# A change to a kernel

A Trainium2 kernel in raw Bass. Each change is traced through the code before it is run; then its result is given, and at the end why.

## The inputs

From the reference program:

~~~python
kernel_name = 'mk_gps_d2_gnn_r32_e562d3'
~~~

The reference program's inputs, by name, type and shape:

~~~text
x: float32 [625, 256]
src: int32 [20000]
dst: int32 [20000]
L0_gnn_W_l: float32 [256, 256]
L0_gnn_W_r: float32 [256, 256]
L0_gnn_att: float32 [4, 64]
L0_gnn_bias: float32 [256]
L0_gnn_gamma: float32 [256]
L0_gnn_beta: float32 [256]
L0_mix_ln1_g: float32 [256]
L0_mix_ln1_b: float32 [256]
L0_mix_Wx: float32 [256, 256]
L0_mix_bx: float32 [256]
L0_mix_Wq: float32 [32, 4]
L0_mix_Wk: float32 [32, 4]
L0_mix_Wv: float32 [32, 32]
L0_mix_Wo: float32 [256, 256]
L0_mix_bo: float32 [256]
L0_mix_ln2_g: float32 [256]
L0_mix_ln2_b: float32 [256]
L0_mix_W1: float32 [256, 1024]
L0_mix_b1: float32 [1024]
L0_mix_W2: float32 [1024, 256]
L0_mix_b2: float32 [256]
L0_ffn_gate_w: float32 [256, 16]
L0_ffn_gate_b: float32 [16]
L0_ffn_w1: float32 [16, 256, 512]
L0_ffn_w2: float32 [16, 256, 512]
L0_ffn_w3: float32 [16, 512, 256]
L1_gnn_Wq: float32 [256, 256]
L1_gnn_bq: float32 [256]
L1_gnn_Wk: float32 [256, 256]
L1_gnn_bk: float32 [256]
L1_gnn_Wv: float32 [256, 256]
L1_gnn_bv: float32 [256]
L1_gnn_Wskip: float32 [256, 256]
L1_gnn_bskip: float32 [256]
L1_gnn_Wgate: float32 [1, 768]
L1_gnn_bgate: float32 [1]
L1_gnn_ln_w: float32 [256]
L1_gnn_ln_b: float32 [256]
L1_gnn_prelu_a: float32 []
L1_mix_kln_weight: float32 [8, 1, 32]
L1_mix_kln_bias: float32 [8, 1, 32]
L1_mix_vln_weight: float32 [8, 1, 32]
L1_mix_vln_bias: float32 [8, 1, 32]
L1_ffn_ln1_w: float32 [256]
L1_ffn_ln2_w: float32 [256]
L1_ffn_wq: float32 [256, 256]
L1_ffn_wk: float32 [128, 256]
L1_ffn_wv: float32 [128, 256]
L1_ffn_wo: float32 [256, 256]
L1_ffn_router_w: float32 [8, 256]
L1_ffn_w1: float32 [8, 682, 256]
L1_ffn_w2: float32 [8, 256, 682]
L1_ffn_w3: float32 [8, 682, 256]
~~~

## The kernel

This version passes the check below. Parts that the changes do not touch are left out, as marked.

~~~python
from contextlib import ExitStack
import numpy as np
import concourse.bass as bass
from concourse import mybir
ALU = mybir.AluOpType
ACT = mybir.ActivationFunctionType
AX = mybir.AxisListType
F32 = mybir.dt.float32
BF16 = mybir.dt.bfloat16
F32R = mybir.dt.float32r
FP16 = mybir.dt.float16
I32 = mybir.dt.int32
U32 = mybir.dt.uint32
N, D, E = 625, 256, 20000
P, T = 125, 5
K2 = D // 128
CHUNKS = [(0, 375, (0, 1, 2)), (375, 250, (3, 4))]
H = 4
# ... lines 19 to 21 left out
NG = EC // G
NBLK = 8
DH = D // NBLK
KR = 4
# ... lines 26 to 29 left out
BANKS = 8
SINGLE = 0
NC = N
LOWEST = -3e38
VW = 96
LATE = 12
# ... lines 36 to 45 left out
HALF = (N + 1) // 2
CW = HALF + 1
DW = 628
STEP = 5120
SEG = 4
assert 2 * SEG * G * P < STEP and STEP * SEG * G * P < 2 ** 24 and N - HALF <= HALF
# ... lines 52 to 66 left out
for _layer in WCOLS:
    _at = 0
    for _n, _c in _layer:
        WOFF[_n] = (_at, _c)
        _at += _c
    W_SIZES.append(_at)
PARTS = (slice(0, 112), slice(112, P))
SLOTS = 128
FOLDS = 5
NBLK0 = (2 * N - NE0) // SLOTS + NE0
HT0, HT1 = 128, 128
TILES0 = [(m, min(HT0, HID0 - m * HT0)) for m in range((HID0 + HT0 - 1) // HT0)]
TILES1 = [(m, min(HT1, HID1 - m * HT1)) for m in range((HID1 + HT1 - 1) // HT1)]
UNITS0 = [TILES0]
UNITS1 = [TILES1[:4], TILES1[4:]]
NBLK1 = (2 * N - NE1) // SLOTS + NE1
ROWS_BEFORE = [8 * LATE * G + 16 * (NG - LATE)] * 2 + [8 * (NG - LATE)] * 2
def after(eng, sem, value):
    if not (isinstance(value, int) and value <= 0):
        eng.wait_ge(sem, value)
# ... lines 87 to 99 left out
    before = 16 * SINGLE * G * (1 - which) + 8 * (j - SINGLE * G + odd * (1 - 2 * which))
    return g * (8 * G) + before
class Chain:
    def __init__(self, eng, sem, base=0):
        self.eng, self.sem, self.base, self.n = eng, sem, base, 0
    def note(self, ins):
        self.n += 1
        return ins.then_inc(self.sem, 1)
    def fence(self):
        self.eng.wait_ge(self.sem, self.base + self.n)
    def link(self, ins):
        self.note(ins)
        self.fence()
ARENA = 18436
def build(nc, x_in, src_in, dst_in, rows_in, vec0_in, vec1_in, fb_in, w0_in, w1_in, w2_in, mixw_in, exp0_in,
          exp0o_in, exp1_in, exp1o_in, exp1r_in, rope_in, out):
    ctx = ExitStack()
    with ctx:
        sems = {}
        def sem(name):
            if name not in sems:
                sems[name] = ctx.enter_context(nc.semaphore(name))
            return sems[name]
        def sb(name, shape, dt=F32):
            return ctx.enter_context(nc.sbuf_tensor(name, shape, dt))
        xl_tab = nc.dram_tensor("xl_tab", [N, D], F32).ap()
        row_tab = [nc.dram_tensor(f"row_tab{i}", [N, D], F32).ap() for i in range(2)]
        slot_y = nc.dram_tensor("slot_y", [NBLK0 * SLOTS, D], F32).ap()
        pair_scores = [nc.dram_tensor(f"pair_scores{i}", [N * NC, H], F32).ap() for i in range(2)]
# ... lines 129 to 134 left out
        lower = sb("lower", [P, N])
        block4 = sb("block4", [NBLK * KR, D])
        block32 = sb("block32", [128, 128])
        iota_n = sb("iota_n", [P, DW], FP16)
# ... lines 139 to 143 left out
        fa, fb_, fc, fd = (sb(n, [128, K2, N]) for n in ("fa", "fb", "fc", "fd"))
# ... lines 145 to 157 left out
        nblocks, first, upto = sb("nblocks", [P, NE0]), sb("first", [P, NE0]), sb("upto", [P, NE0])
        eprod = fd[0:P, 0, 0:NE0 * NE0].rearrange("p (a b) -> p a b", b=NE0)
        bcmp = fd[0:P, 1, 0:NBLK0 * NE0].rearrange("p (a b) -> p a b", b=NE0)
        bown = sb("bown", [P, NBLK0])
        nblocks_i, bown_i = sb("nblocks_i", [P, NE0], I32), sb("bown_i", [P, NBLK0], I32)
        slotf, sloti = sb("slotf", [P, 2, T]), sb("sloti", [P, 2, T], I32)
        before = sb("before", [P, P], BF16)
        ones16 = sb("ones16", [P, P], BF16)
        before_e = sb("before_e", [P, NE0, NE0])
        iota_b = sb("iota_b", [P, NBLK0])
        node_f = sb("node_f", [P, T])
        iota_s = sb("iota_s", [P, SLOTS], FP16)
        one16 = sb("one16", [P, 2], FP16)
        slot_rel = sb("slot_rel", [P, 2 * T])
        ids = sb("ids", [SLOTS, 4, 1], I32)
        gpart, gate = sb("gpart", [P, 3, T]), sb("gate", [P, T])
        rmx, rneg, rden, rrec = (sb(n, [P, T * H]) for n in ("rmx", "rneg", "rden", "rrec"))
        rmx_a = sb("rmx_a", [P, T * H])
        edge_ids = sb("edge_ids", [P, 3, EC], I32)
        srci, dsti, celli = (edge_ids[:, w, :] for w in range(3))
# ... lines 178 to 182 left out
        cnt = sb("cnt", [P, T, N])
        mask_words = sb("mask_words", [128, (T * N + 1) // 2])
        nmask = mask_words[0:P, :].bitcast(BF16)[:, 0:T * N].rearrange("p (t n) -> p t n", t=T)
        with nc.sbuf_tensor("arena", [128, ARENA], F32) as arena:
# ... lines 187 to 206 left out
        assert at + 2 * T * ROWS + 2 * T * D <= ARENA and at + 2 * T * G * P <= ARENA - FF // 128 * (D + N)
# ... lines 208 to 211 left out
        raw, steps_hi = (wres[0:P, k, 0:T * CW].rearrange("p (m n) -> p m n", m=T)
                         for k in range(K2))
        assert T * CW <= WOFF["gate0"][0]
        def split_buffers(segment):
            if isinstance(segment, int) and segment == NG // SEG - 1:
                return [prob_words[:, k * T * CW:(k + 1) * T * CW].rearrange("p (m n) -> p m n", m=T) for k in range(2)]
            return [raw, steps_hi]
        at = ARENA - FF // 128 * (D + N)
        w2 = arena[:, at:at + FF // 128 * D].rearrange("p (k n) -> p k n", n=D)
        at += FF // 128 * D
        mlp = arena[:, at:at + FF // 128 * N].rearrange("p (k n) -> p k n", n=N)
        assert at + FF // 128 * N <= ARENA
        sdense = arena[0:P, 0:5 * H * NC].rearrange("p (s n h) -> p s n h", s=5, h=H)
        SDENSE = [(0, 1), (2, 3), (4, 1), (3, 0), (1, 2)]
        at = 5 * H * NC
        masked, prob, probT = (arena[0:P, at + i * 3 * N:at + (i + 1) * 3 * N].rearrange("p (s n) -> p s n", s=3)
                               for i in range(3))
        assert at + 9 * N <= ARENA and 2 * T * CW <= 6 * N
        prob_words = arena[0:P, at + 3 * N:at + 9 * N]
        at = 0
        rope = arena[:, at:at + 2 * N].rearrange("p (w n) -> p w n", w=2)
        at += 2 * N
        fq = arena[:, at:at + 2 * K2 * N].rearrange("p (k w n) -> p k w n", k=K2, w=2)
        assert at + 2 * K2 * N <= 4 * H * N
# ... lines 236 to 253 left out
        sel = arena[0:P, at:at + 2 * T * SLOTS].bitcast(FP16).rearrange("p (s q n) -> p s q n", s=2, n=SLOTS)
        assert at + 2 * T * SLOTS <= ARENA
        banks = [ctx.enter_context(nc.psum_tensor(f"bank{b}", [128, 512], F32)) for b in range(BANKS)]
# ... lines 257 to 309 left out
        def _(pe):
# ... lines 311 to 359 left out
            def count_group(g, s):
                pe.wait_ge(sem("onehot"), g + 1)
                if g % SEG == 0:
                    after(pe, sem("counts_read"), g // SEG)
                count(s, range(G), g % SEG == 0).then_inc(sem("onehot_used"), 1)
            def rows_of(g, s, late, r):
# ... lines 366 to 368 left out
                after(pe, sem("z_read"), g * NP + (r + 1 - NP))
# ... lines 370 to 481 left out
            def late_group(g, b, segment):
                s = b % 2
                for r in range(NP):
                    rows_of(g, s, 1, r)
                    if r == 0:
                        pe.wait_ge(sem("onehot"), g + (1 - BEHIND))
                        if b == 0:
                            pe.wait_ge(sem("counts_read"), segment)
# ... lines 490 to 501 left out
            def attend(name, scores, v_rows, tiles_of):
# ... lines 503 to 511 left out
                def sum_v(i):
# ... lines 513 to 517 left out
                    for t in range(tiles_of(m)):
                        mm = pe.matmul(banks[b][0:P, h * 128:h * 128 + VW], probT[:, i % 3, t * P:(t + 1) * P],
# ... lines 520 to 532 left out
                        sum_v(i - 3)
                ring["n"] = BANKS
            attend("l0", None, lambda t, h: xlr[:, t, h * HD:h * HD + VW], all_tiles)
            def experts(name, nblk, units, w_in, w_out, n_out):
                nu = len(units)
                def row_nodes(b, s):
                    pe.wait_ge(sem(name + "_sel"), b + 1)
                    after(pe, sem(name + "_ids"), b)
                    mm = pe.matmul(banks[7][:, 0:2], sel[:, s, 0, :], one16[:, :], start=True, stop=True)
                    mm.then_inc(sem(name + "_nodes"), 1)
                def turn_rows(b, q):
                    pe.wait_ge(sem(f"gathered{q}"), rows_fetched(name, b, q))
                    after(pe, sem(name + "_xsT"), b)
                    for k in range(K2):
                        mm = pe.transpose(banks[0][:, k * 128:(k + 1) * 128], xs[:, q, k * 128:(k + 1) * 128],
                                          ident[:, :])
                    mm.then_inc(sem(name + "_turned"), 1)
                def hidden(b, s):
                    pe.wait_ge(sem(f"{name}_in{s}"), (b - s) * 8 + 16)
                    pe.wait_ge(sem(name + "_xsT"), b + 1)
                    for j, tiles in enumerate(units):
                        buf = j if nu == 2 else s
                        after(pe, sem(name + "_mul"), b * nu + (j - 1))
                        for q in range(2):
                            for i, (m, rows) in enumerate(tiles):
                                for k in range(K2):
                                    mm = pe.matmul(banks[1 + 2 * q + buf][0:rows, i * SLOTS:(i + 1) * SLOTS],
# ... lines 560 to 562 left out
                def output(b, s):
                    pe.wait_ge(sem(name + f"_wout{s}"), ((b - s) * 8 + 16) * n_out)
                    pe.wait_ge(sem(name + "_mul"), b * nu + nu)
                    after(pe, sem(name + "_ycopied"), b - 1)
                    flat = [x for tiles in units for x in tiles]
                    for m, rows in flat:
                        mm = pe.matmul(banks[5 + s][:, 0:D], hid[0:rows, s, m, :], w_out(s, m), start=(m == 0),
# ... lines 570 to 597 left out
            experts("e0", NBLK0, UNITS0,
# ... lines 599 to 660 left out
        def _(dve):
# ... lines 662 to 689 left out
            def rmsnorm(src, dst, weight, junk, done):
                for t in range(T):
                    own.note(v.tensor_tensor_reduce(junk[:, t, :], src[:, t, :], src[:, t, :], 1.0 / D, 0.0, ALU.mult,
                                                    ALU.add, rsum[:, t:t + 1]))
                own.fence()
                inverse_root(rstd[:, :], rsum[:, :], 1.0, 1e-6)
                for t in range(T):
                    ins = v.scalar_tensor_tensor(dst[:, t, :], src[:, t, :], rstd[:, t:t + 1], Vt(1, weight), ALU.mult,
                                                 ALU.mult)
                ins.then_inc(done, 1)
# ... lines 700 to 705 left out
            att_rows = banks[T + NP - 1][0:P, D:2 * D]
            def row_sums(r):
                return banks[T + r][0:P, 0:len(PIECES[r]) * D]
# ... lines 709 to 714 left out
            def weigh(rows):
                cells = rows.rearrange("p (g c) -> p g c", g=G)
                return v.tensor_tensor(cells, cells, att_rows.unsqueeze(1).to_broadcast([P, G, D]), ALU.mult)
# ... lines 718 to 721 left out
            def add_rows(g, *pieces):
                s = g % 2
                dve.wait_ge(sem(f"gathered{s}"), (g // 2 + 1) * (G * 16))
                for r in pieces:
                    dve.wait_ge(sem("z_made"), g * NP + (r + 1))
                    if g == 0 and r == NP - 1:
                        early.note(v.tensor_copy(att_rows, Vt(0, "att")))
                    piece = part_of(gat[:, s, 0, :], r)
                    ins = v.tensor_tensor(piece, piece, row_sums(r), ALU.add)
                    if r < NP - 1:
                        ins.then_inc(sem("z_read"), 1)
                    else:
                        early.note(ins)
            def score_rows(g):
                s = g % 2
                dve.wait_ge(sem("z_read"), g * NP + NP - 1)
                early.fence()
# ... lines 739 to 741 left out
                if g >= 2:
                    for w in range(2):
                        after(dve, sem(f"scattered{w}"), scores_written(w, g - 1, 0, g - 1))
# ... lines 745 to 750 left out
            def onehots(g, b):
                s = b % 2
                after(dve, sem("onehot_used"), g - 1)
                onehot_columns(g, s, range(G)).then_inc(sem("onehot"), 1)
            def onehot_columns(g, s, columns):
                for j in columns:
                    at = bass.ds(g * G + j, 1)
                    v.tensor_scalar(oh_dst[s][:, j, :], iota_n[:, :], dstf[:, at], None, ALU.is_equal)
                    ins = v.tensor_scalar(oh_src[s][:, j, :], iota_n[:, 0:CW], srcf[:, at], src_step[:, at],
                                          ALU.is_equal, ALU.mult)
# ... lines 761 to 780 stand in the diff
                def ready(r):
                    n = 16 * len(PIECES[r])
                    before = LATE // 2 * G * 16 if r == 0 else 0
                    dve.wait_ge(sem(f"gathered{s}" if r == 0 else f"gathered{2 + s}"),
                                g * (n // 2) + (before + n - n // 2 * (LATE + s)))
                def onehot_column(j):
                    return onehot_columns(g + (1 - BEHIND), 1 - s, (j,))
                def add_fetched(r):
                    piece = part_of(fetched, r)
                    return v.tensor_tensor(piece, piece, row_sums(r), ALU.add)
                ready(0)
                dve.wait_ge(sem("z_made"), g * NP + 1)
# ... lines 793 to 798 stand in the diff
                onehot_column(1)
                ch.fence()
                v.tensor_tensor(part_of(scored_rows, 1), fifth, row_sums(1), ALU.max).then_inc(sem("z_read"), 1)
                onehot_column(2)
                ready(2)
                dve.wait_ge(sem("z_made"), g * NP + 3)
                ch.note(add_fetched(2))
                onehot_column(3)
                dve.wait_ge(sem("z_read"), g * NP + NP - 1)
                ch.fence()
                ch.note(leaky(fetched, FETCHED))
                onehot_column(4).then_inc(sem("onehot"), 1)
                ch.fence()
                weigh(scored_rows).then_inc(sem("z_read"), 1)
                dve.wait_ge(sem("z_read"), g * NP + NP)
                for w in range(2):
                    after(dve, sem(f"scattered{w}"), scores_written(w, g - 1, 0, b - 1))
                head_sums(s, scored_rows).then_inc(sem("scored"), 1)
# ... lines 817 to 823 stand in the diff
            dve.wait_ge(sem("x_in"), 16 * len(PARTS))
            layernorm(x, xn, 1e-5, (sem("xn"), T))
            dve.wait_ge(sem("edges_in"), 32 * len(PARTS))
            own.note(v.tensor_copy(srcf[:, :], srci))
            own.note(v.tensor_copy(dstf[:, :], dsti))
            own.fence()
            own.link(v.scalar_tensor_tensor(cellf[:, :], dstf[:, :], float(NC), srcf[:, :], ALU.mult, ALU.add))
# ... lines 831 to 833 left out
            own.link(v.tensor_scalar(src_step[:, :], srcf[:, :], float(HALF), None, ALU.is_ge))
            own.link(v.scalar_tensor_tensor(srcf[:, :], src_step[:, :], -float(HALF), srcf[:, :], ALU.mult, ALU.add))
            own.note(v.tensor_scalar(src_step[:, :], src_step[:, :], float(STEP - 1), 1.0, ALU.mult, ALU.add))
# ... lines 837 to 840 left out
            dve.wait_ge(sem("iotas"), 5)
            v.tensor_scalar(node_neg[:, :], node_f[:, :], -1.0, None, ALU.mult).then_inc(sem("node_neg"), 1)
# ... lines 843 to 849 left out
            own.note(v.tensor_tensor(tb[:, :, :], xn[:, :, :], V(0, "bo"), ALU.add))
# ... lines 851 to 857 left out
            for t in range(T):
                bank, freed = got(dve, ("qv", t))
                qv = bank[0:P, 0:288].rearrange("p (h c) -> p h c", h=NBLK)
                own.note(v.tensor_copy(te[:, t, 0:32].rearrange("p (h r) -> p h r", h=NBLK), qv[:, :, 0:KR]))
# ... lines 862 to 869 left out
            own.fence()
# ... lines 871 to 873 left out
            def spread(a):
                return a.unsqueeze(3).to_broadcast([P, T, NBLK, KR])
# ... lines 876 to 945 left out
            ch = Chain(dve, sem("edge_own"), late0)
            for b in range(4):
                late_group(LATE + b, b, ch, LATE // 4 - 2)
            per = ch.n
            with dve.Fori(LATE // 4 + 1, NG // 4 - 1) as i:
                ch = Chain(dve, sem("edge_own"), i * per + (late0 + per - (LATE // 4 + 1) * per))
                for b in range(4):
                    late_group(i * 4 + b, b, ch, i - 2)
            ch = Chain(dve, sem("edge_own"), late0 + per + (NG // 4 - 1 - (LATE // 4 + 1)) * per)
            for b in range(4):
                late_group(NG - 4 + b, b, ch, NG // 4 - 3)
            for g in range(NG - BEHIND + 1, NG):
                onehots(g, g % 2)
            def merge_scores(m):
                dve.wait_ge(sem(f"sdense{m % 3}"), 32 * len(PARTS) * (m // 3 + 1))
                first, second = (sdense[:, q, :, :].rearrange("p n h -> p (n h)") for q in SDENSE[m])
                v.tensor_tensor(first, first, second, ALU.max).then_inc(sem("merged"), 1)
                dve.wait_ge(sem("merged"), m + 1)
            for segment in range(NG // SEG - 2, NG // SEG):
                take_counts(segment, own)
            dve.wait_ge(sem("counts_taken"), NG // SEG)
            for m in range(T):
                own.note(v.tensor_scalar(nmask[:, m, :], cnt[:, m, :], 0.0, -BIG, ALU.is_equal, ALU.mult))
                v.tensor_scalar(cnt[:, m, :], cnt[:, m, :], 1.0, None, ALU.max).then_inc(sem("met"), 1)
            own.fence()
            def add_logs(m):
                dve.wait_ge(sem("log_met"), m + 1)
                own.link(v.tensor_tensor(cnt[:, m, :], cnt[:, m, :], nmask[:, m, :], ALU.add))
            merge_scores(0)
            add_logs(0)
            def attend(name, take_scores, tiles_of, guard, dst, beside=None):
                def maxima(i):
# ... lines 978 to 981 left out
                    v.tensor_scalar(rneg[:, i:i + 1], rmx[:, i:i + 1], -1.0, None, ALU.mult)\
                        .then_inc(sem(name + "_max"), 1)
                def normalize(m):
# ... lines 985 to 988 left out
                    own.link(v.scalar_tensor_tensor(rrec[:, cols], rmx[:, cols], -0.5 * BIG, rrec[:, cols], ALU.is_ge,
# ... lines 990 to 992 left out
                    v.tensor_tensor(dst[:, m, :].rearrange("p (h c) -> p h c", h=H),
                                    banks[b][0:P, :].rearrange("p (h c) -> p h c", h=H)[:, :, 0:HD],
                                    rrec[:, cols].unsqueeze(2).to_broadcast([P, H, HD]), ALU.mult)\
# ... lines 996 to 1005 left out
                        beside(i)
                normalize(T - 1)
                read_out(dve, name, "agg")
            def l0_take(i, m, h):
# ... lines 1010 to 1017 stand in the diff
                    parts = chunks_upto(tiles_of(m))
                    for c, off, w, _ in parts:
                        bank, freed = got(dve, (name, "s", i, c))
                        v.tensor_tensor_reduce(
                            masked[:, i % 3, off:off + w], bank[0:P, 0:w], mask(m, off, w), scale, -3e38,
                            ALU.add, ALU.max, (rmx if c == 0 else rmx_a)[:, i:i + 1]).then_inc(freed, 1)
                    read_out(dve, name, "s", i)
                    if len(parts) == 2:
                        own.link(v.tensor_tensor(rmx[:, i:i + 1], rmx[:, i:i + 1], rmx_a[:, i:i + 1], ALU.max))
# ... lines 1027 to 1038 left out
            def route(name, gate_name, ne, nblk, bias, eps):
                for t in range(T):
                    bank, freed = got(dve, (gate_name, t))
                    if bias is None:
                        ins = v.tensor_copy(lg[:, t, 0:ne], bank[0:P, 0:ne])
                    else:
                        ins = v.tensor_tensor(lg[:, t, 0:ne], bank[0:P, 0:ne], bias, ALU.add)
                    ins.then_inc(freed, 1)
                read_out(dve, gate_name)
                wide = lambda a: a[:, :].unsqueeze(2).to_broadcast([P, T, ne])
# ... lines 1049 to 1055 left out
                for t in range(T):
                    own.note(v.max(top8[:, t, :], pr[:, t, 0:ne]))
                own.fence()
                for t in range(T):
                    own.note(v.max_index(topi[:, t, :], top8[:, t, :], pr[:, t, 0:ne]))
                own.fence()
                own.link(v.tensor_copy(topf[:, :, :], topi[:, :, :]))
                for t in range(T):
                    for j in range(2):
                        own.note(v.tensor_scalar(pick[:, j, t, :], iota_e[:, :], topf[:, t, j:j + 1], None,
                                                 ALU.is_equal))
                own.fence()
# ... lines 1068 to 1072 left out
                own.link(v.tensor_tensor(wtop[:, :, :], top8[:, :, 0:2],
                                         rinv[:, :].unsqueeze(2).to_broadcast([P, T, 2]), ALU.mult))
# ... lines 1075 to 1080 left out
                for t in range(1, T):
                    own.note(v.tensor_tensor(rank[:, t, :], rank[:, t, :], total[:, t - 1, :], ALU.add))
                    own.link(v.tensor_tensor(total[:, t, :], total[:, t, :], total[:, t - 1, :], ALU.add))
                own.link(v.tensor_scalar(nblocks_i[:, :], total[:, T - 1, :], float(SLOTS - 1), None, ALU.add))
                own.link(v.tensor_scalar(nblocks_i[:, :], nblocks_i[:, :], SLOTS.bit_length() - 1, None,
                                         ALU.logical_shift_right))
                own.link(v.tensor_copy(nblocks[:, :], nblocks_i[:, :]))
                own.link(v.tensor_tensor(eprod[:, :, :], before_e[:, :, :],
                                         nblocks[:, :].unsqueeze(1).to_broadcast([P, NE0, NE0]), ALU.mult))
                own.link(v.tensor_reduce(first[:, :], eprod[:, :, :], AX.X, ALU.add))
                own.link(v.tensor_tensor(upto[:, :], first[:, :], nblocks[:, :], ALU.add))
                own.link(v.tensor_scalar(first[:, :], first[:, :], float(SLOTS), None, ALU.mult))
                own.link(v.tensor_tensor(rank[:, :, :], rank[:, :, :],
                                         first[:, :].unsqueeze(1).to_broadcast([P, T, NE0]), ALU.add))
# ... lines 1095 to 1097 left out
                own.note(v.tensor_copy(slot_rel[:, :], slotf[:, :, :].rearrange("p j t -> p (j t)")))
                v.tensor_copy(sloti[:, :, :], slotf[:, :, :]).then_inc(sem(name + "_routed"), 1)
                own.fence()
                def owners():
                    own.link(v.tensor_tensor(bcmp[:, 0:nblk, 0:ne], iota_b[:, 0:nblk].unsqueeze(2).to_broadcast([P, nblk, ne]),
                                             upto[:, 0:ne].unsqueeze(1).to_broadcast([P, nblk, ne]), ALU.is_ge))
                    own.link(v.tensor_reduce(bown[:, 0:nblk], bcmp[:, 0:nblk, 0:ne], AX.X, ALU.add))
                    v.tensor_scalar(bown_i[:, 0:nblk], bown[:, 0:nblk], float(ne - 1), None, ALU.min)\
                        .then_inc(sem(name + "_routed"), 1)
                return owners
            def experts(name, nblk, units, owners, then):
                nu = len(units)
                def select(b, s):
                    after(dve, sem(name + "_nodes"), b - 1)
                    after(dve, sem(name + "_shift"), b)
                    base = FOLDS * b + (FOLDS * NBLK0 if name == "e1" else 0)
                    here = sel[:, s, :, :]
                    def fold(k, ins):
                        ins.then_inc(sem("folds"), 1)
                        dve.wait_ge(sem("folds"), base + (k + 1))
                    v.tensor_tensor(here, iota_s[:, :].unsqueeze(1).to_broadcast([P, 2 * T, SLOTS]),
                                    slot_rel[:, :].unsqueeze(2).to_broadcast([P, 2 * T, SLOTS]), ALU.is_equal)\
                        .then_inc(sem("folds"), 1)
                    dve.wait_ge(sem("folds"), base + 1)
                    v.tensor_scalar(slot_rel[:, :], slot_rel[:, :], float(SLOTS), None, ALU.subtract)\
                        .then_inc(sem(name + "_shift"), 1)
                    fold(1, v.tensor_tensor(here[:, 0:T, :], here[:, 0:T, :], here[:, T:2 * T, :], ALU.add))
                    fold(2, v.tensor_tensor(here[:, 0:T, :], here[:, 0:T, :],
                                            node_f[:, :].unsqueeze(2).to_broadcast([P, T, SLOTS]), ALU.mult))
                    fold(3, v.tensor_tensor(here[:, 0:2, :], here[:, 0:2, :], here[:, 2:4, :], ALU.add))
                    fold(4, v.tensor_tensor(here[:, 0, :], here[:, 0, :], here[:, 1, :], ALU.add))
                    v.tensor_tensor(here[:, 0, :], here[:, 0, :], here[:, 4, :], ALU.add)\
                        .then_inc(sem(name + "_sel"), 1)
                def node_ids(b, q):
                    dve.wait_ge(sem(name + "_nodes"), b + 1)
                    after(dve, sem(name + "_turned"), b - 3)
                    v.tensor_copy(ids[:, q, :], banks[7][:, 0:1]).then_inc(sem(name + "_ids"), 1)
                def step(b, q):
                    s = q % 2
                    if not (isinstance(b, int) and b + 3 >= nblk):
                        node_ids(b + 3, (q + 3) % 4)
                    if not (isinstance(b, int) and b + 4 >= nblk):
                        select(b + 4, s)
                    after(dve, sem(name + "_out"), b - 1)
                    for j, tiles in enumerate(units):
                        buf = j if nu == 2 else s
                        dve.wait_ge(sem(name + "_silu"), b * nu + (j + 1))
                        for i0, m0, n, rows in runs(tiles):
                            ins = v.tensor_tensor(hid[0:rows, s, m0:m0 + n, :],
                                                  banks[3 + buf][0:rows, i0 * SLOTS:(i0 + n) * SLOTS]
                                                  .rearrange("p (m n) -> p m n", n=SLOTS),
                                                  silu[0:rows, buf, i0:i0 + n, :], ALU.mult)
                        ins.then_inc(sem(name + "_mul"), 1)
                    if not (isinstance(b, int) and b == 0):
                        copy_y(b - 1, 1 - s)
                def copy_y(b, s):
# ... lines 1154 to 1156 left out
                    v.tensor_copy(ys[:, s, :], banks[5 + s][:, 0:D]).then_inc(sem(name + "_ycopied"), 1)
# ... lines 1158 to 1174 left out
            owners = route("e0", "gate0", NE0, NBLK0, vec[0:P, V_GATEB:V_GATEB + NE0], 0.0)
            experts("e0", NBLK0, UNITS0, owners, lambda t: own.note(v.bn_stats(stats[:, t, :], x[:, t, :])))
            layernorm(x, xn, 1e-5, (sem("xn"), 3 * T), stats_of=())
            from_fm("xnT2", fa)
            for c, (off, w, _) in enumerate(CHUNKS):
                bank, freed = got(dve, ("gq", 1, c))
                for rows, to in halves(1, off, w):
                    ins = v.tensor_scalar(to, bank[rows, 0:w], fbias[rows, FB_BQ + 1:FB_BQ + 2], None, ALU.add)
                ins.then_inc(freed, 1)
# ... lines 1184 to 1193 left out
            hb = lambda r: hstat[:, r, :].unsqueeze(2).to_broadcast([P, T * NBLK, DH])
            def gate_parts(t):
                skip = xlr[:, t, D:2 * D]
                own.link(v.tensor_tensor(ta[:, t, :], skip, te[:, t, :], ALU.subtract))
                for j, (a, w) in enumerate(((skip, "wg_skip"), (te[:, t, :], "wg_rst"), (ta[:, t, :], "wg_diff"))):
                    own.note(v.tensor_tensor_reduce(tb[:, t, :], a, Vt(1, w), 1.0, 0.0, ALU.mult, ALU.add,
                                                    gpart[:, j, t:t + 1]))
                    own.fence()
# ... lines 1202 to 1294 left out
        def _(act):
# ... lines 1296 to 1306 left out
            def hot_rows(g, s, late):
                act.wait_ge(sem(f"rows{s}"), g * 8 + (16 - 8 * s))
                after(act, sem("z_made"), g * NP - NP)
                for t in range(T + 1):
# ... lines 1311 to 1313 left out
                    if t > 0:
                        act.wait_ge(sem("apart"), g * T + t)
                        ins = a.activation(hot[late, s][:, t - 1, :], apart[late, s][:, t - 1, :], ACT.Relu,
                                           scale=-1.0, bias=1.0)
                ins.then_inc(sem("rows_hot"), 1)
            def read_counts(segment):
                to = split_buffers(segment)[0]
                act.wait_ge(sem("onehot_used"), segment * SEG + SEG)
                if to is raw:
                    after(act, sem("counts_taken"), segment)
                for m in range(T):
                    ins = a.activation(to[:, m, :], banks[m][0:P, 0:CW], ACT.Copy)
                ins.then_inc(sem("counts_read"), 1)
            def split_counts(segment):
                counts, steps = split_buffers(segment)
                act.wait_ge(sem("counts_read"), segment + 1)
                a.activation(steps[:, :, :], counts[:, :, :], ACT.Copy, scale=1.0 / STEP, bias=ROUNDER)\
                    .then_inc(sem("counts_up"), 1)
                act.wait_ge(sem("counts_up"), segment + 1)
                a.activation(steps[:, :, :], steps[:, :, :], ACT.Copy, bias=-ROUNDER)\
                    .then_inc(sem("counts_split"), 1)
# ... lines 1335 to 1337 left out
            act.wait_ge(sem("tables"), 16 * len(PARTS))
# ... lines 1339 to 1394 left out
            def experts(name, nblk, units):
                nu = len(units)
                def copy_turned(b, s):
                    act.wait_ge(sem(name + "_turned"), b + 1)
                    after(act, sem(name + "_hid"), (b - 1) * nu)
# ... lines 1400 to 1405 left out
                def step(b, q):
# ... lines 1407 to 1410 left out
                    for j, tiles in enumerate(units):
                        buf = j if nu == 2 else s
                        act.wait_ge(sem(name + "_hid"), b * nu + (j + 1))
                        after(act, sem(name + "_mul"), b * nu + (j - 1))
                        for i0, m0, n, rows in runs(tiles):
                            ins = a.activation(silu[0:rows, buf, i0:i0 + n, :],
                                               banks[1 + buf][0:rows, i0 * SLOTS:(i0 + n) * SLOTS]
                                               .rearrange("p (m n) -> p m n", n=SLOTS), ACT.Silu)
                        ins.then_inc(sem(name + "_silu"), 1)
# ... lines 1420 to 1424 left out
            def four_groups(g, segment):
                last = isinstance(g, int) and g + 4 >= NG
                read_counts(segment)
                hot_rows(g + 1, 1, 1)
                split_counts(segment)
# ... lines 1430 to 1436 left out
            for segment in range(NG // SEG - 2, NG // SEG):
                read_counts(segment)
                split_counts(segment)
            for m in range(T):
                act.wait_ge(sem("met"), m + 1)
                a.activation(cnt[:, m, :], cnt[:, m, :], ACT.Ln).then_inc(sem("log_met"), 1)
# ... lines 1443 to 1447 left out
            a.activation(cnt[:, :, :], cnt[:, :, :], ACT.Copy, scale=HD ** 0.5).then_inc(sem("logs_scaled"), 1)
            experts("e0", NBLK0, UNITS0)
            from_fm("xnT2", fa)
            act.wait_ge(sem("e0_added"), 2 * T)
            for c, (off, w, _) in enumerate(CHUNKS):
                bank, freed = got(act, ("gq", 0, c))
                for rows, to in halves(0, off, w):
                    ins = a.activation(to, bank[rows, 0:w], ACT.Identity, bias=fbias[rows, FB_BQ:FB_BQ + 1])
                ins.then_inc(freed, 1)
# ... lines 1457 to 1466 left out
            experts("e1", NBLK1, UNITS1)
        @block.gpsimd
        def _(pool):
            p = nc.gpsimd
            own = Chain(pool, sem("pool_own"))
            own.note(p.memset(ident[:, :], 0.0))
            own.note(p.memset(lower[:, :], 0.0))
            own.note(p.memset(block4[:, :], 1.0))
            own.note(p.memset(block32[:, :], 0.0))
            own.fence()
            p.affine_select(out=ident[:, :], in_=ident[:, :], compare_op=ALU.not_equal, fill=1.0, base=0,
                            pattern=[[-1, 128]], channel_multiplier=1).then_inc(sem("ident"), 2)
            p.iota(iota_n[:, :], pattern=[[1, DW]], base=0, channel_multiplier=0,
                   allow_small_or_imprecise_dtypes=True).then_inc(sem("iotas"), 1)
            p.iota(node_f[:, :], pattern=[[P, T]], base=0, channel_multiplier=1,
                   allow_small_or_imprecise_dtypes=True).then_inc(sem("iotas"), 1)
            p.iota(iota_s[:, :], pattern=[[1, SLOTS]], base=0, channel_multiplier=0,
                   allow_small_or_imprecise_dtypes=True).then_inc(sem("iotas"), 1)
            p.memset(one16[:, :], 1.0).then_inc(sem("iotas"), 1)
            p.iota(iota_e[:, :], pattern=[[1, NE0]], base=0, channel_multiplier=0,
                   allow_small_or_imprecise_dtypes=True).then_inc(sem("iotas"), 1)
            own.note(p.affine_select(out=lower[:, :], in_=lower[:, :], compare_op=ALU.is_ge, fill=-BIG,
                                     base=(T - 1) * P, pattern=[[-1, N]], channel_multiplier=1))
            b4 = block4[:, :].rearrange("p (b c) -> p b c", b=NBLK)
            own.link(p.affine_select(out=b4, in_=b4, compare_op=ALU.is_ge, fill=0.0, base=0,
                                     pattern=[[-KR, NBLK], [0, DH]], channel_multiplier=1))
            own.link(p.affine_select(out=b4, in_=b4, compare_op=ALU.is_ge, fill=0.0, base=KR - 1,
                                     pattern=[[KR, NBLK], [0, DH]], channel_multiplier=-1))
            own.note(p.memset(before[:, :], 1.0))
            own.note(p.memset(before_e[:, :, :], 1.0))
            own.fence()
            own.note(p.affine_select(out=before[:, :], in_=before[:, :], compare_op=ALU.is_gt, fill=0.0, base=0,
                                     pattern=[[1, P]], channel_multiplier=-1))
            own.note(p.affine_select(out=before_e[:, :, :], in_=before_e[:, :, :], compare_op=ALU.is_gt, fill=0.0,
                                     base=0, pattern=[[1, NE0], [-1, NE0]], channel_multiplier=0))
            own.note(p.memset(ones16[:, :], 1.0))
            own.note(p.iota(iota_b[:, :], pattern=[[1, NBLK0]], base=0, channel_multiplier=0,
                            allow_small_or_imprecise_dtypes=True))
            own.fence()
            for q in range(4):
                ins = p.memset(block32[32 * q:32 * q + 32, 32 * q:32 * q + 32], 1.0)
            ins.then_inc(sem("blocks"), 1)
# ... lines 1509 to 1514 left out
            def scatter(g, b, j):
                static = isinstance(g, int)
                which = 0 if static and g < SINGLE else (b + j) % 2
                after(pool, sem(f"scattered{which}"), scores_written(which, g, j, b))
# ... lines 1519 to 1535 left out
            pool.wait_ge(sem("tables"), 16 * len(PARTS))
# ... lines 1537 to 1540 left out
            pool.wait_ge(sem("blank0"), T * 16 * len(PARTS))
            for g in range(2, SINGLE + 2):
                turn(g, g)
            pool.wait_ge(sem("blank1"), T * 16 * len(PARTS))
# ... lines 1545 to 1555 left out
            def choices(name, tab, nblk):
                def gather_rows(b, q):
                    pool.wait_ge(sem(name + "_ids"), b + 1)
                    after(pool, sem(name + "_turned"), b - 3)
# ... lines 1560 to 1563 left out
                pool.wait_ge(sem(name + "_tab"), 16 * len(PARTS))
# ... lines 1565 to 1578 left out
        def _(sp):
# ... lines 1580 to 1591 left out
            def edge_rows(g, s, late):
                after(sp, sem("rows_hot"), g - 1)
# ... lines 1594 to 1599 left out
            sp.wait_ge(sem("blank"), 1)
# ... lines 1601 to 1627 left out
            def load_scores(m, w):
                for rows in PARTS:
                    sp.dma_start(sdense[rows, SDENSE[m][w], :, :].rearrange("p n h -> p (n h)"), cells[w][m][rows])\
                        .then_inc(sem(f"sdense{m % 3}"), 16)
# ... lines 1632 to 1641 left out
            sp.wait_ge(sem("l0_taken"), H)
# ... lines 1643 to 1645 left out
            sp.wait_ge(sem("l0_taken"), 2 * H)
            load_scores(4, 1)
            def expert_weights(name, nblk, nu, w_in, w_outs):
# ... lines 1649 to 1651 left out
                def load_out(b, s):
                    parts = owned(b, *w_outs)
                    after(sp, sem(name + "_out"), b - 1)
# ... lines 1655 to 1657 left out
                def load(b, q):
                    s = q % 2
                    w, = owned(b, w_in)
                    after(sp, sem(name + "_hid"), (b - 1) * nu)
# ... lines 1662 to 1687 left out
            sp.wait_ge(sem("out"), T * 16 * len(PARTS))
# ... lines 1689 to 1753 left out
~~~

## The check

Each version is built for the chip and then run in the instruction-level simulator with its race detector on. The run must end, and the outputs must be finite and agree with the reference within bounds. A version can fail by a data race, a semaphore race, a deadlock, NaN or inf, wrong values, a read of memory that it has not written, or a refusal by the build. The simulator fills memory that was never written with NaN and refuses most reads of bytes that still belong to an earlier tile.

## Change 1, to the kernel above

~~~diff
--- before.py
+++ after.py
@@ -761,20 +761,31 @@
                 return ins
             halves_of_cnt = cnt[:, :, 0:HALF], cnt[:, :, HALF:N]
             def take_counts(segment, ch, first=False):
+                for w in range(2):
+                    if first:
+                        dve.wait_ge(sem(f"blank{w}"), T * 16 * len(PARTS))
+                for part in range(3):
+                    take_part(segment, ch, part, first)
+                    if part < 2:
+                        ch.fence()
+            def take_part(segment, ch, part, first=False):
                 low, high = halves_of_cnt
                 raw, steps_hi = split_buffers(segment)
-                dve.wait_ge(sem("counts_split"), segment + 1)
-                after(dve, sem("counts_taken"), segment)
-                if first:
-                    for w in range(2):
-                        dve.wait_ge(sem(f"blank{w}"), T * 16 * len(PARTS))
-                    ch.note(v.tensor_copy(high, steps_hi[:, :, 0:N - HALF]))
-                    v.scalar_tensor_tensor(low, steps_hi[:, :, 0:HALF], -float(STEP), raw[:, :, 0:HALF], ALU.mult,
-                                           ALU.add).then_inc(sem("counts_taken"), 1)
+                if part == 0:
+                    dve.wait_ge(sem("counts_split"), segment + 1)
+                    after(dve, sem("counts_taken"), segment)
+                    if first:
+                        ch.note(v.tensor_copy(high, steps_hi[:, :, 0:N - HALF]))
+                    else:
+                        ch.note(v.tensor_tensor(high, high, steps_hi[:, :, 0:N - HALF], ALU.add))
+                elif part == 1:
+                    if first:
+                        ch.note(v.tensor_copy(low, raw[:, :, 0:HALF]))
+                    else:
+                        ch.note(v.tensor_tensor(low, low, raw[:, :, 0:HALF], ALU.add))
                 else:
-                    ch.note(v.tensor_tensor(high, high, steps_hi[:, :, 0:N - HALF], ALU.add))
-                    ch.link(v.scalar_tensor_tensor(low, steps_hi[:, :, 0:HALF], -float(STEP), low, ALU.mult, ALU.add))
-                    v.tensor_tensor(low, low, raw[:, :, 0:HALF], ALU.add).then_inc(sem("counts_taken"), 1)
+                    v.scalar_tensor_tensor(low, steps_hi[:, :, 0:HALF], -float(STEP), low, ALU.mult, ALU.add)\
+                        .then_inc(sem("counts_taken"), 1)
             def late_group(g, b, ch, segment):
                 s = b % 2
                 fetched = gat[:, s, 0, :]
@@ -793,6 +804,8 @@
                 add_fetched(0).then_inc(sem("z_read"), 1)
                 dve.wait_ge(sem("onehot_used"), g - BEHIND)
                 onehot_column(0)
+                if b >= 2:
+                    take_part(segment, ch, b - 1)
                 dve.wait_ge(sem("z_made"), g * NP + 2)
                 fifth = part_of(fetched, 1)
                 ch.note(v.tensor_scalar(fifth, row_sums(1), 0.2, None, ALU.mult))
@@ -817,7 +830,7 @@
                 if not (isinstance(g, int) and g + 2 >= NG):
                     copy_indices(g + 2, b + 2)
                 if b == 1:
-                    take_counts(segment, ch)
+                    take_part(segment, ch, 0)
             v.memset(cnt[:, :, :], LOWEST).then_inc(sem("blank"), 1)
             own.note(v.memset(mixw[:, :, :], 0.0))
             v.memset(mixk[:, :, :], 0.0).then_inc(sem("mixw0"), 1)
@@ -1010,8 +1023,8 @@
                 if h == 0 and m > 0:
                     merge_scores(m)
                     add_logs(m)
-                v.tensor_tensor_reduce(masked[:, i % 3, :], sdense[:, SDENSE[m][0], 0:N, h], cnt[:, m, :], 1.0, LOWEST,
-                                       ALU.add, ALU.max, rmx[:, i:i + 1]).then_inc(sem("l0_taken"), 1)
+                v.tensor_tensor_reduce(masked[:, i % 3, :], sdense[:, SDENSE[m][0], 0:N, h], cnt[:, m, :], -1.0, 3e38,
+                                       ALU.add, ALU.min, rmx[:, i:i + 1]).then_inc(sem("l0_taken"), 1)
                 dve.wait_ge(sem("l0_taken"), i + 1)
             def from_banks(name, mask, scale, tiles_of):
                 def take(i, m, h):
~~~

### Trace

1. The diff in order.
- Hunk 1: `take_counts` is split into `take_part` with parts 0, 1 and 2. It touches `cnt` halves `low`/`high`, `raw`, `steps_hi`, `counts_split`, `counts_taken`, `blank0`/`blank1` and the chain `ch`. The order of the sums on `low` changes.
- Hunk 2: `late_group` calls `take_part(segment, ch, b - 1)` after `onehot_column(0)` when `b >= 2`.
- Hunk 3: at `b == 1` the tail calls `take_part(segment, ch, 0)` in place of the whole `take_counts`.
- Hunk 4: `l0_take` goes from scale `1.0`, `LOWEST`, `ALU.max` to `-1.0`, `3e38`, `ALU.min`. It touches `masked[:, i % 3, :]`, `rmx[:, i:i + 1]` and `l0_taken`.

2. Arithmetic of hunk 1. Old non-first form: high += steps, low += -STEP*steps, low += raw. New form: high += steps, low += raw, low += -STEP*steps. The assert `STEP * SEG * G * P < 2 ** 24` bounds the packed counts of one segment below 2^24. `low` before the call holds small edge counts. Does adding raw first lose a bit? With STEP 5120, raw stays below 2^24 by the assert, and the running count is at most some tens of edges per cell in practice, so fp32 holds the integers. The first form copies raw into low and then subtracts: same sum. Closed.

3. Is part 2 ordered after part 1, and part 1 after the previous segment? For b = 2, part 1 is noted on `ch` (`ch.note(v.tensor_tensor(low, low, raw...))`). Later in that same group stand `ch.note(...fifth...)`, `onehot_column(1)` and `ch.fence()`, which waits for everything noted so far, part 1 included. Part 2 is issued in b = 3, after that fence, so its read of `low` is ordered. Part 0 is noted at the end of b = 1; the first `ch.fence()` of b = 2 covers it. The next segment's part 0 does `after(dve, sem("counts_taken"), segment)`, so the preceding part 2 has completed. VectorE needs such waits, since the Trainium skill's Vector engine page says its drain does not make a same-engine read-after-write safe; here the semaphores supply them.

4. Chain totals in the `Fori`. Old per-segment notes: one `note` on high and one `link` on low, 2. New: part 0 one note, part 1 one note, part 2 none, again 2. All four groups share the static batch's `per = ch.n`, so the base `i * per + ...` counts the same instructions in every trip: static batch groups 12 to 15 with segment 1, first trip i = 4 with segment 2, a middle trip i with i - 2, final batch NG//4 - 3. Each segment gets parts 0, 1, 2 at b = 1, 2, 3. Then the tail takes NG//SEG - 2 and NG//SEG - 1 through `take_counts(segment, own)`, with a `ch.fence()` between parts, and `dve.wait_ge(sem("counts_taken"), NG // SEG)` follows. No count is off.

5. Can ACT overwrite `raw` or `steps_hi` while DVE still reads them? `read_counts` does `after(act, sem("counts_taken"), segment)` when the target is `raw`, and `split_counts` follows it on ACT behind a wait on `counts_read` of the same segment. `counts_taken` now rises with part 2, which is issued only after the fences covering parts 0 and 1. So all three readers are finished. Closed by that wait.

6. Does the later increment make a cycle? Segment 1 is taken in groups 13 to 15; its increment comes in group 15 after `onehot_column(0)`. ACT's next batch starts with `read_counts(2)`, needing `counts_taken` >= 2. DVE reaches part 2 of group 15 with `z_made` at 15*NP + 1 and `onehot_used` at 15 - BEHIND. The printed order `read_counts`, `hot_rows(g + 1, 1, 1)`, `split_counts` suggests that the row work for group 15 precedes the next batch's `read_counts`; the rest of `four_groups` is left out. PE's wait `counts_read` >= segment sits at b == 0 and concerns the earlier read. No printed line closes a loop; the middle of the ACT body is unseen.

7. The `first` call: the waits on `blank0`/`blank1` now come before `counts_split`. They still precede the first write to `cnt`, which the blank DMAs read after `v.memset(cnt..., LOWEST)`. Closed.

8. Hunk 4. The argument order is fixed by `rmsnorm`: `tensor_tensor_reduce(junk, src, src, 1.0 / D, 0.0, ALU.mult, ALU.add, rsum)`: elementwise op, then scale, then reduction from the seed. So the new call writes masked = -(score + cnt) and rmx = min of that = -max(score + cnt). Do the readers expect the flipped sign?

9. Readers of `rmx`: `v.tensor_scalar(rneg[:, i:i + 1], rmx[:, i:i + 1], -1.0, None, ALU.mult)` in the shared `maxima`, unchanged, would give +max. `normalize` compares `rmx[:, cols]` with `-0.5 * BIG` by `ALU.is_ge`, which suits a true maximum only. `from_banks` still feeds the same `rmx` with `ALU.max`. Even were `maxima` to skip l0 on an unseen line, `masked` itself is negated, and its reader is not in the diff: ACT's exponential took a positive `masked` before and takes the same scale now. The exponential's own line is left out, but no edit touches it.

10. Values. `pair_scores` was blanked from `cnt` set to LOWEST = -3e38, and 20000 edges fill at most about 5% of the 625*625 cells. For a cell without an edge, score + cnt is near -3e38, with `nmask` adding -BIG. Formerly exp gave 0; now masked is about +3e38. The bias is a row-sized number of ordinary size for a node with edges, so with a positive scale exp is asked for a huge positive argument. The Trainium skill's ScalarE page says an exp overflows far positive, and gives +Inf to +Inf. `prob` therefore holds inf in most columns of almost every row; the row sum `rden` is inf, its reciprocal is 0, and the transposed inf times V, then times 0, yields NaN or inf in `dst`.

11. Weighing. Hunks 1 to 3 close: the fences in b = 2 order `low`, and `counts_taken` protects `raw`. Hunk 4 reverses the sign of `masked` and `rmx` while its printed consumers keep the old convention. It strikes on every schedule in layer 0's softmax, and the blank cells turn it into overflow rather than merely different numbers. The forecast is non-finite values; finite wrong values are the second possibility if a clamp stands in an unseen line.

Verdict before the run: it produces NaN or inf (chance of passing: 4 in 100).

### Result

The version produced NaN or inf.

~~~text
NonfiniteError: dt.float32@arena_set+12500:[[18436, 125], [1, 625]]_acted has 70036 nonfinite elements, 89.64608%
~~~

## Trying a fix

Steps 8 to 10 found it. Arena offset 12500 is 5 * H * NC, slot 0 of `masked`; 70036 of its 125 * 625 values fail after an activation, 89.64608%. `l0_take` must again supply positive sums and their maximum, because `maxima` and `normalize` also serve `from_banks`.

~~~diff
--- before.py
+++ after.py
@@ -1024,6 +1024,6 @@
                     merge_scores(m)
                     add_logs(m)
-                v.tensor_tensor_reduce(masked[:, i % 3, :], sdense[:, SDENSE[m][0], 0:N, h], cnt[:, m, :], -1.0, 3e38,
-                                       ALU.add, ALU.min, rmx[:, i:i + 1]).then_inc(sem("l0_taken"), 1)
+                v.tensor_tensor_reduce(masked[:, i % 3, :], sdense[:, SDENSE[m][0], 0:N, h], cnt[:, m, :], 1.0, LOWEST,
+                                       ALU.add, ALU.max, rmx[:, i:i + 1]).then_inc(sem("l0_taken"), 1)
                 dve.wait_ge(sem("l0_taken"), i + 1)
             def from_banks(name, mask, scale, tiles_of):
~~~

With positive sums in `masked` and their maximum in `rmx`, the blanked cells lie far below the row maximum and their exponentials go to 0. No count or space changes. The split of `take_counts` stays: the run already passed through its groups and reached layer 0, and each part is fenced before the next. The remaining risk is a wrong count in `cnt` that the non-finite values hid, which the exact integer sums make unlikely. Chance of passing: 93 in 100.

The patched version passed the check.

The run confirms that restoring the sign removes the overflow, and that the split in `take_part` passes with it: the patched version is the kernel with hunks 1 to 3 alone. Nothing was run on a chip. The patch cures the fault and gives up hunk 4 whole. "each part is fenced before the next" is false in the late groups: part 1 precedes the first printed `ch.fence()` of `b == 2`, harmlessly, as part 0 writes `high` and part 1 `low`. That the blanked cells' exponentials go to 0 holds only for a row with at least one edge: in a row with none every cell holds the fill, and `normalize` compares `rmx` with `-0.5 * BIG`.

## Why change 1 failed

A masked reduction and its readers must agree on sign: in a row that has an edge, the fill has to lie far below the row maximum when the exponential is taken. The argument order in `rmsnorm` and the readers in `maxima` and `normalize` give the rule. Before the change, scale `1.0` with `ALU.max` protected these lines, because empty cells stayed hugely negative.

A chip would likely be harmed too (not run): the ScalarE page says exp overflows far positive, so the probabilities would be infinite. The checker only finds it early.

The trace in hindsight. The forecast was right. Steps 8 to 10 decided it, and they hold in their main point. Step 10 expected inf "in most columns of almost every row"; the message gives 89.6% for one 125 by 625 slice. It followed the inf on to `dst`, but the check stopped at the activation. Step 9 relied on the left-out exponential line, step 10 on left-out blanking transfers, and step 6 on the left-out rest of `four_groups`. The failing run shows that no clamp saves the exponential. The patched version keeps the split counts of steps 2 to 7 and passed, so the open doubt of step 6 about a cycle did not come true in the simulator.

To carry over. When a change flips the scale and the max/min of a masked reduction, follow the sign of both its outputs into every reader, and put the mask's fill value through the exponential.
